# A change to a kernel

A Trainium2 kernel in raw Bass. Each change is traced through the code before it is run; then its result is given, and at the end why.

## The inputs

From the reference program:

~~~python
kernel_name = 'mk_dlrm_tower_d1_rec_r8_8b07ad'
~~~

The reference program's inputs, by name, type and shape:

~~~text
dense_ctx: float32 [2048, 16]
ids: int32 [2048, 39]
tbl_0: float32 [12500, 16]
tbl_1: float32 [1250, 16]
tbl_2: float32 [125000, 16]
tbl_3: float32 [1000, 16]
tbl_4: float32 [125000, 16]
tbl_5: float32 [12500, 16]
tbl_6: float32 [12500, 16]
tbl_7: float32 [1250, 16]
tbl_8: float32 [1250, 16]
tbl_9: float32 [1000, 16]
tbl_10: float32 [1000, 16]
tbl_11: float32 [1000, 16]
tbl_12: float32 [1000, 16]
tbl_13: float32 [1250, 16]
tbl_14: float32 [1250, 16]
tbl_15: float32 [1000, 16]
tbl_16: float32 [125000, 16]
tbl_17: float32 [12500, 16]
tbl_18: float32 [1250, 16]
tbl_19: float32 [1250, 16]
tbl_20: float32 [12500, 16]
tbl_21: float32 [125000, 16]
tbl_22: float32 [125000, 16]
tbl_23: float32 [1000, 16]
tbl_24: float32 [1250, 16]
tbl_25: float32 [1000, 16]
tbl_26: float32 [1000, 16]
tbl_27: float32 [1000, 16]
tbl_28: float32 [1000, 16]
tbl_29: float32 [12500, 16]
tbl_30: float32 [12500, 16]
tbl_31: float32 [1000, 16]
tbl_32: float32 [1000, 16]
tbl_33: float32 [12500, 16]
tbl_34: float32 [125000, 16]
tbl_35: float32 [125000, 16]
tbl_36: float32 [1250, 16]
tbl_37: float32 [1000, 16]
tbl_38: float32 [125000, 16]
W_top1: float32 [272, 512]
b_top1: float32 [512]
W_top2: float32 [512, 256]
b_top2: float32 [256]
W_top3: float32 [256, 1]
L0_rec_w0: float32 [39, 39, 128]
L0_rec_w1: float32 [39, 64, 128]
L0_rec_w2: float32 [39, 64, 128]
L0_rec_b0: float32 [128]
L0_rec_b1: float32 [128]
L0_rec_b2: float32 [128]
~~~

## The kernel

This version passes the check below.

~~~python
import concourse.bass as bass
from concourse import mybir
from contextlib import ExitStack
F32 = mybir.dt.float32
I32 = mybir.dt.int32
F32R = mybir.dt.float32r
ALU = mybir.AluOpType
ACT = mybir.ActivationFunctionType
AXIS = mybir.AxisListType
B, F, D, P = 2048, 39, 16, 128
S = 128
HALF = S // 2
GROUPS = B // P
CHUNKS = 4
CB = P // CHUNKS
N = CB * D
DIAG = 3
T0 = 7
R0 = DIAG * F
R0_LAST = 2 * F
TX = 20
WRAP = 20
COLS = B * D
QUAD = 4
RING = 4
SL0, SLX = -(-T0 // QUAD), TX // QUAD
SLC = SL0 + 2 * SLX
FIRST_TILE = (0, 4, 16, 8, 12)
SPLITS0 = [(0, 0, 2)]
SPLITSX = [(1, 0, 2), (2, 0, 2), (2, 3, 1), (3, 0, 2)]
EARLY = 3
SPLITS_C = len(SPLITS0) + 2 * len(SPLITSX)
PAIR_RING = 2
assert GROUPS and CHUNKS * sum(n == 2 for _, _, n in SPLITS0 + 2 * SPLITSX) % PAIR_RING == 0
SPLIT_TILES = [FIRST_TILE[k] + at + i for k, at, n in SPLITSX for i in range(n) if n == 2]
PLAIN_TILES = [t for t in range(TX - 1) if t not in SPLIT_TILES]
W_SPLITS = len(SPLIT_TILES) + 1
W_ORDER = (1, 2, 0)
X0_DIAG_DMAS, X0_PAIRS_DMAS, ST_DMAS = 2 * DIAG, 3, 4
RAW_DMAS, WEIGHT_DMAS, TOP_DMAS = 4, 8, 6
H1, H2, DENSE = 512, 256, 16
NB = 512
def top_order():
    steps = []
    for n in range(B // NB + 1):
        if n < B // NB:
            steps += [("h1", n, m) for m in range(H1 // P)]
        if n > 0:
            steps += [("h2", n - 1, m) for m in range(H2 // P)] + [("y", n - 1, 0)]
    return steps
TOP_ORDER = top_order()
TOP_STEPS = len(TOP_ORDER)
def last_h1(n):
    return TOP_ORDER.index(("h1", n, H1 // P - 1)) + 1
def build(nc, tables, ids, dense_t, w0f, w0s, w1, w2, b0, b1, b2, wt1, bt1, wt2, bt2, wt3, out):
    xt = nc.dram_tensor("x0_transposed", [F + WRAP, COLS], F32, kind="Internal").ap()
    ctx = ExitStack()
    with ctx:
        def sb(name, shape, dt=F32):
            return ctx.enter_context(nc.sbuf_tensor(name, shape, dt))
        def ps(name):
            return ctx.enter_context(nc.psum_tensor(name, [P, N], F32))
        def sem(name):
            return ctx.enter_context(nc.semaphore(name))
        x0_pairs = [sb(f"x0_pairs{i}", [P, TX, N]) for i in range(2)]
        x0_diag = sb("x0_diag", [P, T0 + 1, N])
        prod = sb("prod", [P, RING, QUAD, N])
        pair_hi = sb("pair_hi", [P, PAIR_RING, 2, N], F32R)
        pair_lo = sb("pair_lo", [P, PAIR_RING, 2, N], F32R)
        half_parts = sb("half_parts", [P, N], F32R)
        xk1 = sb("xk1", [P, N])
        xk2 = sb("xk2", [P, N])
        logit01 = sb("logit01", [P, CB + B])
        logit2 = sb("logit2", [P, CB + B])
        idx = sb("idx", [P, F], I32)
        emb = sb("emb", [P, F * D])
        stage = sb("stage", [P, CHUNKS, D // 2, CB])
        ident = sb("ident", [P, P])
        w0_sb = sb("w0_sb", [P, T0, S])
        w_plain = [sb(f"w{n}_plain", [P, len(PLAIN_TILES), S]) for n in (1, 2)]
        splits = [2, W_SPLITS, W_SPLITS]
        w_hi = [sb(f"w{n}_hi", [P, splits[n], S], F32R) for n in range(3)]
        w_lo = [sb(f"w{n}_lo", [P, splits[n], S], F32R) for n in range(3)]
        wt3_sb = sb("wt3_sb", [P, H2 // P])
        b0_sb = sb("b0_sb", [P, 1])
        b1_sb = sb("b1_sb", [P, 1])
        b2_sb = sb("b2_sb", [P, 1])
        bt1_sb = sb("bt1_sb", [P, H1 // P])
        bt2_sb = sb("bt2_sb", [P, H2 // P])
        w0_swapped = x0_pairs[1][0:R0, 0:2, :].rearrange("p a n -> p (a n)")[:, 0:T0 * S]
        w_raw = [x0_pairs[1][:, 2 + 2 * i:4 + 2 * i, :].rearrange("p a n -> p (a n)")[:, 0:W_SPLITS * S]
                 for i in range(2)]
        w_raw.insert(0, w0_sb[0:R0, 0:2, :].rearrange("p t s -> p (t s)"))
        def top_part(first, n):
            return x0_pairs[0][:, first:first + n, :].rearrange("p a n -> p (a n)")
        wt1a_sb, wt1b_sb, wt1c_sb = top_part(0, 1), top_part(1, 1), top_part(2, 1)[0:DENSE]
        wt2_sb = top_part(3, 2).rearrange("p (t n) -> p t n", n=H2)
        dense_sb = top_part(5, 4)[0:DENSE]
        h2_sb = top_part(9, 4).rearrange("p (i m n) -> p i m n", i=2, n=NB)
        y_sb = top_part(13, 4)[0:1]
        h1_sb = x0_diag[:].rearrange("p (i m) n -> p i m n", i=2)
        z = [ps("z0"), ps("z1"), ps("z2")]
        turned = [ps("turned0"), ps("turned1")]
        direct01 = [ps("direct01_0"), ps("direct01_1")]
        direct2 = ps("direct2")
        top = z + direct01 + [direct2]
        swapped_in = sem("swapped_in")
        raw_in = sem("raw_in")
        w0_summed = sem("w0_summed")
        w_hi_ready = sem("w_hi_ready")
        w_split = sem("w_split")
        weights_in = sem("weights_in")
        top_weights_in = sem("top_weights_in")
        ident_zero = sem("ident_zero")
        ident_ready = sem("ident_ready")
        idx_in = sem("idx_in")
        gather_started = sem("gather_started")
        gathered = sem("gathered")
        turned_ready = sem("turned_ready")
        stage_ready = sem("stage_ready")
        xt_stored = sem("xt_stored")
        x0_diag_in = sem("x0_diag_in")
        x0_pairs_in = [sem(f"x0_pairs_in{i}") for i in range(2)]
        prod_ready = sem("prod_ready")
        hi_ready = sem("hi_ready")
        lo_ready = sem("lo_ready")
        slot_free = sem("slot_free")
        xk_ready = [sem("xk1_ready"), sem("xk2_ready")]
        direct01_ready = sem("direct01_ready")
        direct2_ready = sem("direct2_ready")
        direct01_cleared = sem("direct01_cleared")
        summed01 = sem("summed01")
        summed2 = sem("summed2")
        h_ready = sem("h_ready")
        h_relu = sem("h_relu")
        y_stored = sem("y_stored")
        block = ctx.enter_context(nc.Block())
        @block.sync
        def _(sp):
            sp.dma_start(w0_swapped, w0s).then_inc(swapped_in, 16)
            sp.dma_start(w0_sb[0:R0].rearrange("p t s -> p (t s)"), w0f).then_inc(swapped_in, 16)
            plain = len(PLAIN_TILES)
            for n, w in enumerate((w1, w2)):
                raw = w_raw[n + 1].rearrange("p (t s) -> p t s", s=S)
                sp.dma_start(raw[:, 0:W_SPLITS - 1], w[:, plain:TX - 1]).then_inc(raw_in, 16)
                sp.dma_start(raw[:, W_SPLITS - 1], w[:, TX - 1]).then_inc(raw_in, 16)
            loads = [(w_plain[0][:], w1[:, 0:plain]), (w_plain[1][:], w2[:, 0:plain]),
                     (b0_sb[:], b0), (b1_sb[:], b1), (b2_sb[:], b2),
                     (bt1_sb[:], bt1), (bt2_sb[:], bt2), (wt3_sb[:], wt3)]
            assert len(loads) == WEIGHT_DMAS
            for dst, src in loads:
                sp.dma_start(dst, src).then_inc(weights_in, 16)
            slots_done = sp.alloc_register("slots_done")
            def ahead(value):
                return value if isinstance(value, int) else sp.snap(value)
            def store_group(bt):
                first = ahead(bt * (P * D))
                sp.wait_ge(stage_ready, 2 * (bt + 1))
                cols = xt[:, bass.ds(first, P * D)].rearrange(
                    "f (c e n) -> f c e n", c=CHUNKS, e=2)
                for half in range(2):
                    src = stage[half:2 * F:2].rearrange("p c d b -> p c (d b)")
                    sp.dma_start(cols[0:F, :, half, :], src).then_inc(xt_stored, 16)
                    sp.dma_start(cols[F:F + WRAP, :, half, :], src[0:WRAP]).then_inc(xt_stored, 16)
            def load_chunk(bt, c):
                first = ahead(bt * (P * D) + c * N)
                slots = (bt * CHUNKS + c) * SLC - SLC + SL0 + 1
                if not isinstance(bt, int):
                    sp.reg_mov(slots_done, slots)
                    slots = slots_done
                if c == 0:
                    sp.wait_ge(xt_stored, 16 * ST_DMAS * (bt + 1))
                if not (isinstance(bt, int) and bt == c == 0):
                    sp.wait_ge(prod_ready, slots)
                chunk = xt[:, bass.ds(first, N)]
                for i in range(DIAG):
                    rows = slice(i * F, (i + 1) * F)
                    shifted = bass.AP(tensor=chunk.tensor, offset=chunk[i:i + F].offset,
                                      ap=[[COLS, F], [DIAG * COLS, T0], [1, N]])
                    sp.dma_start(x0_diag[rows, 0:T0, :], shifted).then_inc(x0_diag_in, 16)
                    sp.dma_start(x0_diag[rows, T0, :], chunk[0:F]).then_inc(x0_diag_in, 16)
                buf, loaded = x0_pairs[c % 2], x0_pairs_in[c % 2]
                for half in range(2):
                    src = chunk[half:half + F - 1].rearrange("(t two) n -> t two n", two=2)[:, 0, :]
                    sp.dma_start(buf[half * HALF:(half + 1) * HALF, 0:TX - 1, :],
                                 src.partition_broadcast(HALF)).then_inc(loaded, 16)
                src = chunk[F - 1:F].rearrange("o n -> (o n)")
                sp.dma_start(buf[:, TX - 1, :], src.partition_broadcast(P)).then_inc(loaded, 16)
            def load_top():
                sp.wait_ge(prod_ready, (GROUPS * CHUNKS - 1) * SLC + SL0 + 1)
                loads = [
                    (wt1a_sb[0:HALF], wt1[HALF:P]), (wt1a_sb[HALF:P], wt1[0:HALF]),
                    (wt1b_sb, wt1[P:2 * P]), (wt1c_sb, wt1[2 * P:2 * P + DENSE]),
                    (wt2_sb, wt2.rearrange("(t p) n -> p t n", p=P)), (dense_sb, dense_t),
                ]
                assert len(loads) == TOP_DMAS
                for dst, src in loads:
                    sp.dma_start(dst, src).then_inc(top_weights_in, 16)
            store_group(0)
            sp.wait_ge(w0_summed, 1)
            sp.wait_ge(w_split, 3)
            load_chunk(0, 0)
            def group(bt, last):
                for c in range(CHUNKS):
                    if c == 2 and not last:
                        store_group(bt + 1)
                    if c < CHUNKS - 1:
                        load_chunk(bt, c + 1)
                    elif not last:
                        load_chunk(bt + 1, 0)
                    else:
                        load_top()
            with sp.Fori(0, GROUPS - 1) as bt:
                group(bt, False)
            group(GROUPS - 1, True)
            sp.wait_ge(h_relu, TOP_STEPS)
            sp.dma_start(out, y_sb).then_inc(y_stored, 16)
            sp.wait_ge(y_stored, 16)
        @block.gpsimd
        def _(pool):
            nc.gpsimd.memset(ident[:], 0.0).then_inc(ident_zero, 1)
            pool.wait_ge(ident_zero, 1)
            nc.gpsimd.affine_select(out=ident[:], in_=ident[:], compare_op=ALU.not_equal, fill=1.0,
                                    base=0, pattern=[[-1, P]], channel_multiplier=1
                                    ).then_inc(ident_ready, 1)
            def gather(bt, first):
                if not first:
                    pool.wait_ge(gathered, 16 * F * bt)
                    pool.sem_inc(gather_started, 1)
                pool.dma_start(idx[:], ids[bass.ds(bt * P, P), :]).then_inc(idx_in, 16)
                pool.wait_ge(idx_in, 16 * (bt + 1))
                if not first:
                    pool.wait_ge(turned_ready, 2 * bt)
                pool.sem_inc(gather_started, 1)
                for f in range(F):
                    nc.gpsimd.indirect_dma_start(
                        out=emb[:, f * D:(f + 1) * D], out_offset=None, in_=tables[f],
                        in_offset=bass.IndirectOffsetOnAxis(ap=idx[:, f:f + 1], axis=0),
                    ).then_inc(gathered, 16)
            gather(0, True)
            with pool.Fori(1, GROUPS) as bt:
                gather(bt, False)
        @block.vector
        def _(dve):
            nc.vector.memset(direct01[1][:], 0.0).then_inc(direct01_cleared, 1)
            nc.vector.memset(z[2][:], 0.0).then_inc(summed2, 1)
            dve.sem_inc(slot_free, RING)
            dve.wait_ge(swapped_in, 32)
            w0 = w0_sb[0:R0].rearrange("p t s -> p (t s)")
            nc.vector.tensor_tensor(w0, w0, w0_swapped, ALU.add).then_inc(w0_summed, 1)
            for i, n in enumerate(W_ORDER):
                rows = w_raw[n].shape[0]
                dve.wait_ge(w_hi_ready, i + 1)
                nc.vector.tensor_tensor(w_lo[n][0:rows].rearrange("p t s -> p (t s)"), w_raw[n],
                                        w_hi[n][0:rows].bitcast(F32).rearrange("p t s -> p (t s)"),
                                        ALU.subtract).then_inc(w_split, 1)
            def product(slot, pos, a, xk):
                rows, n = a.shape[0], a.shape[1]
                dve.wait_ge(slot_free, slot + 1)
                nc.vector.tensor_tensor(prod[0:rows, pos % RING, 0:n, :], a,
                                        xk.unsqueeze(1).broadcast_to([rows, n, N]),
                                        ALU.mult).then_inc(prod_ready, 1)
            def low_parts(split, rows, pos, at, n, pair):
                dve.wait_ge(hi_ready, split + 1)
                held = prod[:, pos % RING]
                if n == 1:
                    nc.vector.tensor_tensor(half_parts[HALF:P], held[HALF:P, at, :],
                                            half_parts[HALF:P].bitcast(F32),
                                            ALU.subtract).then_inc(lo_ready, 1)
                else:
                    nc.vector.tensor_tensor(pair_lo[0:rows, pair % PAIR_RING],
                                            held[0:rows, at:at + 2, :],
                                            pair_hi[0:rows, pair % PAIR_RING].bitcast(F32),
                                            ALU.subtract).then_inc(lo_ready, 1)
            def layer(splits, first_tile, tiles, rows, copies, xk, slot, pos, split, pair):
                for k, t in enumerate(first_tile):
                    product(slot + k, pos + k, copies[0:rows, t:min(t + QUAD, tiles), :], xk)
                    for at_slot, at, n in splits:
                        if at_slot == k - 1:
                            low_parts(split, rows, pos + at_slot, at, n, pair)
                            split = split + 1
                            pair += n == 2
                return split, pair
            def layer0(slot, pos, chunk, split, pair):
                dve.wait_ge(x0_diag_in, 16 * X0_DIAG_DMAS * (chunk + 1))
                return layer(SPLITS0, range(0, T0, QUAD), T0, R0, x0_diag, x0_diag[0:R0, T0, :],
                             slot, pos, split, pair)
            def sum01(chunk, c):
                nc.vector.tensor_reduce(logit01[:, bass.ds(chunk * CB, CB)],
                                        direct01[(c - 1) % 2][:].rearrange("p (d b) -> p b d", b=CB),
                                        AXIS.X, ALU.add).then_inc(summed01, 1)
            def sum2(chunk):
                dve.wait_ge(direct2_ready, chunk + 1)
                nc.vector.tensor_reduce(logit2[:, bass.ds(chunk * CB, CB)],
                                        direct2[:].rearrange("p (d b) -> p b d", b=CB),
                                        AXIS.X, ALU.add).then_inc(summed2, 1)
            dve.wait_ge(direct01_cleared, 1)
            layer0(0, 0, 0, 0, 0)
            def group(bt, last):
                pair = 1
                for c in range(CHUNKS):
                    chunk = bt * CHUNKS + c
                    slot, pos = SL0 + chunk * SLC, SL0 + c * SLC
                    split = len(SPLITS0) + chunk * SPLITS_C
                    copies = x0_pairs[c % 2]
                    dve.wait_ge(x0_pairs_in[c % 2],
                                16 * X0_PAIRS_DMAS * (bt * (CHUNKS // 2) + c // 2 + 1))
                    dve.wait_ge(xk_ready[0], chunk + 1)
                    split, pair = layer(SPLITSX, FIRST_TILE, TX, P, copies, xk1[:],
                                        slot, pos, split, pair)
                    slot, pos = slot + SLX, pos + SLX
                    if not (last and c == CHUNKS - 1):
                        split, pair = layer0(slot, pos, chunk + 1, split, pair)
                        slot, pos = slot + SL0, pos + SL0
                    sum2(chunk)
                    dve.wait_ge(direct01_ready, 2 * chunk + 1)
                    sum01(chunk, c)
                    dve.wait_ge(xk_ready[1], chunk + 1)
                    split, pair = layer(SPLITSX, FIRST_TILE, TX, P, copies, xk2[:],
                                        slot, pos, split, pair)
            with dve.Fori(0, GROUPS - 1) as bt:
                group(bt, False)
            group(GROUPS - 1, True)
            dve.wait_ge(direct01_ready, 2 * GROUPS * CHUNKS)
            sum01(GROUPS * CHUNKS, 0)
            sum2(GROUPS * CHUNKS)
        @block.scalar
        def _(act):
            def fill_stage(bt):
                if not (isinstance(bt, int) and bt == 0):
                    act.wait_ge(xt_stored, 16 * ST_DMAS * bt)
                for q in range(2):
                    act.wait_ge(turned_ready, 2 * bt + q + 1)
                    nc.scalar.copy(stage[0:2 * F, :, 4 * q:4 * q + 4, :].rearrange("p c d b -> p d c b"),
                                   turned[q][0:2 * F].rearrange("p (d c b) -> p d c b", d=4, c=CHUNKS)
                                   ).then_inc(stage_ready, 1)
            def round_splits(splits, rows, slot, pos, pair, held_by):
                for k, at, n in splits:
                    act.wait_ge(prod_ready, slot + k + 1)
                    held = prod[0:rows, (pos + k) % RING]
                    if n == 1:
                        nc.scalar.copy(half_parts[:], held[:, at, :]).then_inc(hi_ready, 1)
                    else:
                        act.wait_ge(slot_free, RING + held_by[-PAIR_RING] + 1)
                        nc.scalar.copy(pair_hi[0:rows, pair % PAIR_RING], held[:, at:at + 2, :]
                                       ).then_inc(hi_ready, 1)
                        held_by.append(slot + k)
                        pair += 1
                return pair
            def hand_on(layer, xk, b, slots):
                act.wait_ge(slot_free, RING + slots)
                nc.scalar.activation(xk[0:HALF], z[layer][0:HALF], ACT.Relu, bias=b[0:HALF])
                nc.scalar.activation(xk[HALF:P], z[layer][0:HALF], ACT.Relu, bias=b[0:HALF]
                                     ).then_inc(xk_ready[layer], 1)
            def direct_0(c):
                nc.scalar.activation(direct01[c % 2][HALF:P], z[0][HALF:P], ACT.Relu, bias=b0_sb[HALF:P]
                                     ).then_inc(direct01_ready, 1)
            def direct_2(chunk, slots):
                act.wait_ge(slot_free, RING + slots)
                act.wait_ge(summed2, chunk + 1)
                nc.scalar.activation(direct2[:], z[2][:], ACT.Relu, bias=b2_sb[:]
                                     ).then_inc(direct2_ready, 1)
            act.wait_ge(raw_in, 16 * RAW_DMAS)
            for n in W_ORDER:
                if n == 0:
                    act.wait_ge(w0_summed, 1)
                nc.scalar.copy(w_hi[n][0:w_raw[n].shape[0]].rearrange("p t s -> p (t s)"), w_raw[n]
                               ).then_inc(w_hi_ready, 1)
            act.wait_ge(weights_in, 16 * WEIGHT_DMAS)
            fill_stage(0)
            act.wait_ge(prod_ready, 1)
            nc.scalar.copy(pair_hi[0:R0, 0], prod[0:R0, 0, 0:2, :]).then_inc(hi_ready, 1)
            hand_on(0, xk1, b0_sb, SL0)
            direct_0(0)
            def group(bt, last):
                pair = 1
                before = SL0 + bt * CHUNKS * SLC
                held_by = [before - 3, before - 2]
                for c in range(CHUNKS):
                    chunk = bt * CHUNKS + c
                    slot, pos = SL0 + chunk * SLC, SL0 + c * SLC
                    pair = round_splits(SPLITSX[:EARLY], P, slot, pos, pair, held_by)
                    direct_2(chunk, slot)
                    pair = round_splits(SPLITSX[EARLY:], P, slot, pos, pair, held_by)
                    slot, pos = slot + SLX, pos + SLX
                    if not (last and c == CHUNKS - 1):
                        pair = round_splits(SPLITS0, R0, slot, pos, pair, held_by)
                    hand_on(1, xk2, b1_sb, slot)
                    nc.scalar.activation(direct01[c % 2][0:HALF], z[1][HALF:P], ACT.Relu, bias=b1_sb[HALF:P]
                                         ).then_inc(direct01_ready, 1)
                    if c == 1 and not last:
                        fill_stage(bt + 1)
                    if last and c == CHUNKS - 1:
                        round_splits(SPLITSX, P, slot, pos, pair, held_by)
                    else:
                        slot, pos = slot + SL0, pos + SL0
                        pair = round_splits(SPLITSX[:EARLY], P, slot, pos, pair, held_by)
                        hand_on(0, xk1, b0_sb, slot)
                        act.wait_ge(summed01, chunk + 1)
                        direct_0(c + 1)
                        pair = round_splits(SPLITSX[EARLY:], P, slot, pos, pair, held_by)
            with act.Fori(0, GROUPS - 1) as bt:
                group(bt, False)
            group(GROUPS - 1, True)
            direct_2(GROUPS * CHUNKS, SLC * CHUNKS * GROUPS)
            for step, (kind, n, m) in enumerate(TOP_ORDER):
                act.wait_ge(h_ready, step + 1)
                acc = top[step % len(top)]
                if kind == "h1":
                    nc.scalar.activation(h1_sb[:, n % 2, m, :], acc[:], ACT.Relu,
                                         bias=bt1_sb[:, m:m + 1]).then_inc(h_relu, 1)
                elif kind == "h2":
                    nc.scalar.activation(h2_sb[:, n % 2, m, :], acc[:], ACT.Relu,
                                         bias=bt2_sb[:, m:m + 1]).then_inc(h_relu, 1)
                else:
                    nc.scalar.copy(y_sb[:, n * NB:(n + 1) * NB], acc[0:1, :]).then_inc(h_relu, 1)
        @block.tensor
        def _(pe):
            def transpose_group(bt):
                pe.wait_ge(gathered, 16 * F * (bt + 1))
                if not (isinstance(bt, int) and bt == 0):
                    pe.wait_ge(stage_ready, 2 * bt)
                for d in range(D // 2):
                    ins = nc.tensor.transpose(turned[d // 4][0:2 * F, d % 4 * P:(d % 4 + 1) * P],
                                              emb[:, d:F * D:D // 2], ident[:])
                    if d % 4 == 3:
                        ins.then_inc(turned_ready, 1)
            def layer(n, splits, first_tile, weights, slot, pos, split, pair):
                whole, hi, lo = weights, w_hi[n], w_lo[n]
                last_slot = len(first_tile) - 1
                for k, t in enumerate(first_tile):
                    held = prod[:, (pos + k) % RING]
                    here = [s for s in splits if s[0] == k]
                    places = range(QUAD if n else min(QUAD, T0 - t))
                    plain = [i for i in places if not any(at <= i < at + m for _, at, m in here)]
                    pe.wait_ge(prod_ready, slot + k + 1)
                    for i in plain:
                        if n:
                            rows, w = P, whole[:, PLAIN_TILES.index(t + i), :]
                        else:
                            rows = R0_LAST if t + i == T0 - 1 else R0
                            w = whole[0:rows, t + i, :]
                        ins = nc.tensor.matmul(z[n][:], w, held[0:rows, i, :],
                                               start=(k == 0 and i == plain[0]),
                                               stop=(k == last_slot and not here and i == plain[-1]))
                    for s in here:
                        _, at, m = s
                        pe.wait_ge(lo_ready, split + 1)
                        if m == 1:
                            terms = [(lo[:, W_SPLITS - 1, :], half_parts[:]),
                                     (hi[:, W_SPLITS - 1, :], half_parts[:])]
                        else:
                            terms = []
                            for i in range(2):
                                j = SPLIT_TILES.index(t + at + i) if n else t + at + i
                                rows = P if n else R0
                                p_hi = pair_hi[0:rows, pair % PAIR_RING, i, :]
                                p_lo = pair_lo[0:rows, pair % PAIR_RING, i, :]
                                w_h, w_l = hi[0:rows, j, :], lo[0:rows, j, :]
                                terms += [(w_l, p_hi), (w_h, p_lo), (w_h, p_hi)]
                            pair += 1
                        for i, (w, x) in enumerate(terms):
                            ins = nc.tensor.matmul(z[n][:], w, x, start=False,
                                                   stop=(k == last_slot and s is here[-1]
                                                         and i == len(terms) - 1))
                        split = split + 1
                    ins.then_inc(slot_free, 1)
                return split, pair
            pe.wait_ge(ident_ready, 1)
            transpose_group(0)
            pe.wait_ge(w0_summed, 1)
            pe.wait_ge(w_split, 3)
            pe.wait_ge(weights_in, 16 * WEIGHT_DMAS)
            layer(0, SPLITS0, range(0, T0, QUAD), w0_sb, 0, 0, 0, 0)
            def group(bt, last):
                pair = 1
                for c in range(CHUNKS):
                    chunk = bt * CHUNKS + c
                    slot, pos = SL0 + chunk * SLC, SL0 + c * SLC
                    split = len(SPLITS0) + chunk * SPLITS_C
                    pe.wait_ge(direct01_ready, 2 * chunk + 1)
                    split, pair = layer(1, SPLITSX, FIRST_TILE, w_plain[0], slot, pos, split, pair)
                    slot, pos = slot + SLX, pos + SLX
                    if c == 1 and not last:
                        transpose_group(bt + 1)
                    if not (last and c == CHUNKS - 1):
                        split, pair = layer(0, SPLITS0, range(0, T0, QUAD), w0_sb,
                                            slot, pos, split, pair)
                        slot, pos = slot + SL0, pos + SL0
                    pe.wait_ge(direct2_ready, chunk + 1)
                    split, pair = layer(2, SPLITSX, FIRST_TILE, w_plain[1], slot, pos, split, pair)
            with pe.Fori(0, GROUPS - 1) as bt:
                group(bt, False)
            group(GROUPS - 1, True)
            pe.wait_ge(top_weights_in, 16 * TOP_DMAS)
            pe.wait_ge(summed01, GROUPS * CHUNKS + 1)
            pe.wait_ge(summed2, GROUPS * CHUNKS + 2)
            pe.wait_ge(direct2_ready, GROUPS * CHUNKS + 1)
            for step, (kind, n, m) in enumerate(TOP_ORDER):
                acc = top[step % len(top)]
                if step >= len(top):
                    pe.wait_ge(h_relu, step - len(top) + 1)
                cols, rows = slice(n * NB, (n + 1) * NB), slice(m * P, (m + 1) * P)
                if kind == "h1":
                    terms = [(wt1a_sb[:, rows], logit01[:, CB + n * NB:CB + (n + 1) * NB]),
                             (wt1b_sb[:, rows], logit2[:, CB + n * NB:CB + (n + 1) * NB]),
                             (wt1c_sb[:, rows], dense_sb[:, cols])]
                elif kind == "h2":
                    pe.wait_ge(h_relu, last_h1(n))
                    terms = [(wt2_sb[:, k, rows], h1_sb[:, n % 2, k, :]) for k in range(H1 // P)]
                else:
                    pe.wait_ge(h_relu, step)
                    terms = [(wt3_sb[:, k:k + 1], h2_sb[:, n % 2, k, :]) for k in range(H2 // P)]
                for k, (w, x) in enumerate(terms):
                    ins = nc.tensor.matmul(acc[0:w.shape[1]], w, x, start=(k == 0),
                                           stop=(k == len(terms) - 1))
                ins.then_inc(h_ready, 1)
def kernel(**inputs):
    import numpy as np
    import concourse.bacc as bacc
    from concourse.bass_utils import run_bass_kernel_spmd
    raw = {k: np.asarray(v) for k, v in inputs.items()}
    h = np.arange(F)
    w0 = raw["L0_rec_w0"]
    w0f = np.zeros((R0, T0, S), w0.dtype)
    w0s = np.zeros((R0, T0, S), w0.dtype)
    for j in range(F // 2 + 1):
        t, rows = j // DIAG, slice(j % DIAG * F, (j % DIAG + 1) * F)
        w0f[rows, t] = w0[h, (h + j) % F]
        if j > 0:
            w0s[rows, t] = w0[(h + j) % F, h]
    def by_tile(w):
        rows = w.reshape(F * HALF, S)
        tiles = [rows[t * P:(t + 1) * P] for t in PLAIN_TILES + SPLIT_TILES]
        tiles.append(np.concatenate([rows[(TX - 1) * P:]] * 2))
        return np.ascontiguousarray(np.stack(tiles, axis=1))
    arrays = {f"in_tbl_{f}": raw[f"tbl_{f}"] for f in range(F)}
    arrays.update(
        in_ids=raw["ids"],
        in_dense_t=np.ascontiguousarray(raw["dense_ctx"].T),
        in_w0f=w0f.reshape(R0, T0 * S),
        in_w0s=w0s.reshape(R0, T0 * S),
        in_w1=by_tile(raw["L0_rec_w1"]),
        in_w2=by_tile(raw["L0_rec_w2"]),
        in_b0=raw["L0_rec_b0"].reshape(S, 1),
        in_b1=raw["L0_rec_b1"].reshape(S, 1),
        in_b2=raw["L0_rec_b2"].reshape(S, 1),
        in_wt1=raw["W_top1"],
        in_bt1=np.ascontiguousarray(raw["b_top1"].reshape(H1 // P, P).T),
        in_wt2=raw["W_top2"],
        in_bt2=np.ascontiguousarray(raw["b_top2"].reshape(H2 // P, P).T),
        in_wt3=np.ascontiguousarray(raw["W_top3"].reshape(H2 // P, P).T),
    )
    nc = bacc.Bacc("TRN2", target_bir_lowering=False, num_devices=1)
    aps = {k: nc.dram_tensor(k, a.shape, mybir.dt.from_np(a.dtype), kind="ExternalInput").ap()
           for k, a in arrays.items()}
    out = nc.dram_tensor("out_y", (1, B), F32, kind="ExternalOutput").ap()
    names = ["ids", "dense_t", "w0f", "w0s", "w1", "w2", "b0", "b1", "b2",
             "wt1", "bt1", "wt2", "bt2", "wt3"]
    build(nc, [aps[f"in_tbl_{f}"] for f in range(F)], *(aps["in_" + k] for k in names), out)
    r = run_bass_kernel_spmd(nc, [arrays], core_ids=[0])
    return r.results[0]["out_y"].reshape(B, 1)
~~~

## The check

Each version is built for the chip and then run in the instruction-level simulator with its race detector on. The run must end, and the outputs must be finite and agree with the reference within bounds. A version can fail by a data race, a semaphore race, a deadlock, NaN or inf, wrong values, a read of memory that it has not written, or a refusal by the build. The simulator fills memory that was never written with NaN and refuses most reads of bytes that still belong to an earlier tile.

## Change 1, to the kernel above

~~~diff
--- before.py
+++ after.py
@@ -26,16 +26,18 @@
 SL0, SLX = -(-T0 // QUAD), TX // QUAD
 SLC = SL0 + 2 * SLX
 FIRST_TILE = (0, 4, 16, 8, 12)
-SPLITS0 = [(0, 0, 2)]
-SPLITSX = [(1, 0, 2), (2, 0, 2), (2, 3, 1), (3, 0, 2)]
+SPLITS0 = []
+SPLITSX = [(1, 0, 2), (2, 0, 2), (2, 3, 1), (3, 0, 2), (4, 0, 2)]
 EARLY = 3
 SPLITS_C = len(SPLITS0) + 2 * len(SPLITSX)
+GATHERS_AHEAD = 28
+GATHERS_AT = [list(r) for r in (range(28, 34), range(34, 39), [], range(0, 8), range(8, 13),
+                                range(13, 18), range(18, 23), range(23, 28))]
 PAIR_RING = 2
 assert GROUPS and CHUNKS * sum(n == 2 for _, _, n in SPLITS0 + 2 * SPLITSX) % PAIR_RING == 0
 SPLIT_TILES = [FIRST_TILE[k] + at + i for k, at, n in SPLITSX for i in range(n) if n == 2]
 PLAIN_TILES = [t for t in range(TX - 1) if t not in SPLIT_TILES]
 W_SPLITS = len(SPLIT_TILES) + 1
-W_ORDER = (1, 2, 0)
 X0_DIAG_DMAS, X0_PAIRS_DMAS, ST_DMAS = 2 * DIAG, 3, 4
 RAW_DMAS, WEIGHT_DMAS, TOP_DMAS = 4, 8, 6
 H1, H2, DENSE = 512, 256, 16
@@ -68,8 +70,7 @@
         pair_hi = sb("pair_hi", [P, PAIR_RING, 2, N], F32R)
         pair_lo = sb("pair_lo", [P, PAIR_RING, 2, N], F32R)
         half_parts = sb("half_parts", [P, N], F32R)
-        xk1 = sb("xk1", [P, N])
-        xk2 = sb("xk2", [P, N])
+        direct01 = [sb(f"direct01_{i}", [P, N]) for i in range(2)]
         logit01 = sb("logit01", [P, CB + B])
         logit2 = sb("logit2", [P, CB + B])
         idx = sb("idx", [P, F], I32)
@@ -78,9 +79,8 @@
         ident = sb("ident", [P, P])
         w0_sb = sb("w0_sb", [P, T0, S])
         w_plain = [sb(f"w{n}_plain", [P, len(PLAIN_TILES), S]) for n in (1, 2)]
-        splits = [2, W_SPLITS, W_SPLITS]
-        w_hi = [sb(f"w{n}_hi", [P, splits[n], S], F32R) for n in range(3)]
-        w_lo = [sb(f"w{n}_lo", [P, splits[n], S], F32R) for n in range(3)]
+        w_hi = [sb(f"w{n}_hi", [P, W_SPLITS, S], F32R) for n in (1, 2)]
+        w_lo = [sb(f"w{n}_lo", [P, W_SPLITS, S], F32R) for n in (1, 2)]
         wt3_sb = sb("wt3_sb", [P, H2 // P])
         b0_sb = sb("b0_sb", [P, 1])
         b1_sb = sb("b1_sb", [P, 1])
@@ -88,9 +88,8 @@
         bt1_sb = sb("bt1_sb", [P, H1 // P])
         bt2_sb = sb("bt2_sb", [P, H2 // P])
         w0_swapped = x0_pairs[1][0:R0, 0:2, :].rearrange("p a n -> p (a n)")[:, 0:T0 * S]
-        w_raw = [x0_pairs[1][:, 2 + 2 * i:4 + 2 * i, :].rearrange("p a n -> p (a n)")[:, 0:W_SPLITS * S]
+        w_raw = [x0_pairs[1][:, 2 + 3 * i:5 + 3 * i, :].rearrange("p a n -> p (a n)")[:, 0:W_SPLITS * S]
                  for i in range(2)]
-        w_raw.insert(0, w0_sb[0:R0, 0:2, :].rearrange("p t s -> p (t s)"))
         def top_part(first, n):
             return x0_pairs[0][:, first:first + n, :].rearrange("p a n -> p (a n)")
         wt1a_sb, wt1b_sb, wt1c_sb = top_part(0, 1), top_part(1, 1), top_part(2, 1)[0:DENSE]
@@ -101,9 +100,9 @@
         h1_sb = x0_diag[:].rearrange("p (i m) n -> p i m n", i=2)
         z = [ps("z0"), ps("z1"), ps("z2")]
         turned = [ps("turned0"), ps("turned1")]
-        direct01 = [ps("direct01_0"), ps("direct01_1")]
-        direct2 = ps("direct2")
-        top = z + direct01 + [direct2]
+        xk0 = ps("xk0")
+        xk1, xk2 = ps("xk1"), ps("xk2")
+        top = z + [xk0, xk1, xk2]
         swapped_in = sem("swapped_in")
         raw_in = sem("raw_in")
         w0_summed = sem("w0_summed")
@@ -114,7 +113,7 @@
         ident_zero = sem("ident_zero")
         ident_ready = sem("ident_ready")
         idx_in = sem("idx_in")
-        gather_started = sem("gather_started")
+        waits_held = sem("waits_held")
         gathered = sem("gathered")
         turned_ready = sem("turned_ready")
         stage_ready = sem("stage_ready")
@@ -125,6 +124,7 @@
         hi_ready = sem("hi_ready")
         lo_ready = sem("lo_ready")
         slot_free = sem("slot_free")
+        xk0_ready = sem("xk0_ready")
         xk_ready = [sem("xk1_ready"), sem("xk2_ready")]
         direct01_ready = sem("direct01_ready")
         direct2_ready = sem("direct2_ready")
@@ -141,7 +141,7 @@
             sp.dma_start(w0_sb[0:R0].rearrange("p t s -> p (t s)"), w0f).then_inc(swapped_in, 16)
             plain = len(PLAIN_TILES)
             for n, w in enumerate((w1, w2)):
-                raw = w_raw[n + 1].rearrange("p (t s) -> p t s", s=S)
+                raw = w_raw[n].rearrange("p (t s) -> p t s", s=S)
                 sp.dma_start(raw[:, 0:W_SPLITS - 1], w[:, plain:TX - 1]).then_inc(raw_in, 16)
                 sp.dma_start(raw[:, W_SPLITS - 1], w[:, TX - 1]).then_inc(raw_in, 16)
             loads = [(w_plain[0][:], w1[:, 0:plain]), (w_plain[1][:], w2[:, 0:plain]),
@@ -150,6 +150,7 @@
             assert len(loads) == WEIGHT_DMAS
             for dst, src in loads:
                 sp.dma_start(dst, src).then_inc(weights_in, 16)
+            sums_done = sp.alloc_register("sums_done")
             slots_done = sp.alloc_register("slots_done")
             def ahead(value):
                 return value if isinstance(value, int) else sp.snap(value)
@@ -164,14 +165,16 @@
                     sp.dma_start(cols[F:F + WRAP, :, half, :], src[0:WRAP]).then_inc(xt_stored, 16)
             def load_chunk(bt, c):
                 first = ahead(bt * (P * D) + c * N)
-                slots = (bt * CHUNKS + c) * SLC - SLC + SL0 + 1
+                sums = bt * CHUNKS + c
+                slots = sums * SLC - SLC + SL0 + 1
                 if not isinstance(bt, int):
+                    sp.reg_mov(sums_done, sums)
                     sp.reg_mov(slots_done, slots)
-                    slots = slots_done
+                    sums, slots = sums_done, slots_done
                 if c == 0:
                     sp.wait_ge(xt_stored, 16 * ST_DMAS * (bt + 1))
                 if not (isinstance(bt, int) and bt == c == 0):
-                    sp.wait_ge(prod_ready, slots)
+                    sp.wait_ge(summed2, sums)
                 chunk = xt[:, bass.ds(first, N)]
                 for i in range(DIAG):
                     rows = slice(i * F, (i + 1) * F)
@@ -179,6 +182,8 @@
                                       ap=[[COLS, F], [DIAG * COLS, T0], [1, N]])
                     sp.dma_start(x0_diag[rows, 0:T0, :], shifted).then_inc(x0_diag_in, 16)
                     sp.dma_start(x0_diag[rows, T0, :], chunk[0:F]).then_inc(x0_diag_in, 16)
+                if not (isinstance(bt, int) and bt == c == 0):
+                    sp.wait_ge(prod_ready, slots)
                 buf, loaded = x0_pairs[c % 2], x0_pairs_in[c % 2]
                 for half in range(2):
                     src = chunk[half:half + F - 1].rearrange("(t two) n -> t two n", two=2)[:, 0, :]
@@ -198,7 +203,7 @@
                     sp.dma_start(dst, src).then_inc(top_weights_in, 16)
             store_group(0)
             sp.wait_ge(w0_summed, 1)
-            sp.wait_ge(w_split, 3)
+            sp.wait_ge(w_split, 2)
             load_chunk(0, 0)
             def group(bt, last):
                 for c in range(CHUNKS):
@@ -223,36 +228,75 @@
             nc.gpsimd.affine_select(out=ident[:], in_=ident[:], compare_op=ALU.not_equal, fill=1.0,
                                     base=0, pattern=[[-1, P]], channel_multiplier=1
                                     ).then_inc(ident_ready, 1)
-            def gather(bt, first):
+            def start_group(bt, first):
                 if not first:
                     pool.wait_ge(gathered, 16 * F * bt)
-                    pool.sem_inc(gather_started, 1)
+                    pool.sem_inc(waits_held, 1)
                 pool.dma_start(idx[:], ids[bass.ds(bt * P, P), :]).then_inc(idx_in, 16)
                 pool.wait_ge(idx_in, 16 * (bt + 1))
                 if not first:
                     pool.wait_ge(turned_ready, 2 * bt)
-                pool.sem_inc(gather_started, 1)
-                for f in range(F):
+                pool.sem_inc(waits_held, 1)
+            def gather(fields):
+                for f in fields:
                     nc.gpsimd.indirect_dma_start(
                         out=emb[:, f * D:(f + 1) * D], out_offset=None, in_=tables[f],
                         in_offset=bass.IndirectOffsetOnAxis(ap=idx[:, f:f + 1], axis=0),
                     ).then_inc(gathered, 16)
-            gather(0, True)
-            with pool.Fori(1, GROUPS) as bt:
-                gather(bt, False)
+            def low_parts(pos, split, pair, gathers):
+                pool.wait_ge(gathered, 16 * gathers)
+                for i, (k, at, n) in enumerate(SPLITSX):
+                    pool.wait_ge(hi_ready, split + i + 1)
+                    if i > 0:
+                        pool.wait_ge(lo_ready, split + i)
+                    held = prod[:, (pos + k) % RING]
+                    if n == 1:
+                        nc.gpsimd.tensor_tensor(half_parts[HALF:P], held[HALF:P, at, :],
+                                                half_parts[HALF:P].bitcast(F32),
+                                                ALU.subtract).then_inc(lo_ready, 1)
+                    else:
+                        nc.gpsimd.tensor_tensor(pair_lo[:, pair % PAIR_RING], held[:, at:at + 2, :],
+                                                pair_hi[:, pair % PAIR_RING].bitcast(F32),
+                                                ALU.subtract).then_inc(lo_ready, 1)
+                        pair += 1
+                return pair
+            def group(bt, fields_at):
+                pair, fields_done = 0, GATHERS_AHEAD
+                if isinstance(bt, int) and bt == GROUPS - 1:
+                    fields_done = 0
+                for c in range(CHUNKS):
+                    split = (bt * CHUNKS + c) * SPLITS_C
+                    for layer in range(2):
+                        between = SLX + (SL0 if layers_between(bt, c) else 0)
+                        pair = low_parts(SL0 + c * SLC + layer * between,
+                                         split + layer * len(SPLITSX), pair,
+                                         (bt + 1) * F + fields_done)
+                        fields = fields_at[2 * c + layer]
+                        fields_done += len(fields)
+                        if fields and fields[0] == 0:
+                            start_group(bt + 2, False)
+                        gather(fields)
+            def layers_between(bt, c):
+                return not (isinstance(bt, int) and bt == GROUPS - 1 and c == CHUNKS - 1)
+            start_group(0, True)
+            gather(range(F))
+            start_group(1, False)
+            gather(range(0, GATHERS_AHEAD))
+            with pool.Fori(0, GROUPS - 2) as bt:
+                group(bt, GATHERS_AT)
+            group(GROUPS - 2, GATHERS_AT[:2] + [[]] * (2 * CHUNKS - 2))
+            group(GROUPS - 1, [[]] * (2 * CHUNKS))
         @block.vector
         def _(dve):
             nc.vector.memset(direct01[1][:], 0.0).then_inc(direct01_cleared, 1)
-            nc.vector.memset(z[2][:], 0.0).then_inc(summed2, 1)
             dve.sem_inc(slot_free, RING)
             dve.wait_ge(swapped_in, 32)
             w0 = w0_sb[0:R0].rearrange("p t s -> p (t s)")
             nc.vector.tensor_tensor(w0, w0, w0_swapped, ALU.add).then_inc(w0_summed, 1)
-            for i, n in enumerate(W_ORDER):
-                rows = w_raw[n].shape[0]
-                dve.wait_ge(w_hi_ready, i + 1)
-                nc.vector.tensor_tensor(w_lo[n][0:rows].rearrange("p t s -> p (t s)"), w_raw[n],
-                                        w_hi[n][0:rows].bitcast(F32).rearrange("p t s -> p (t s)"),
+            for n in range(2):
+                dve.wait_ge(w_hi_ready, n + 1)
+                nc.vector.tensor_tensor(w_lo[n][:].rearrange("p t s -> p (t s)"), w_raw[n],
+                                        w_hi[n][:].bitcast(F32).rearrange("p t s -> p (t s)"),
                                         ALU.subtract).then_inc(w_split, 1)
             def product(slot, pos, a, xk):
                 rows, n = a.shape[0], a.shape[1]
@@ -260,31 +304,12 @@
                 nc.vector.tensor_tensor(prod[0:rows, pos % RING, 0:n, :], a,
                                         xk.unsqueeze(1).broadcast_to([rows, n, N]),
                                         ALU.mult).then_inc(prod_ready, 1)
-            def low_parts(split, rows, pos, at, n, pair):
-                dve.wait_ge(hi_ready, split + 1)
-                held = prod[:, pos % RING]
-                if n == 1:
-                    nc.vector.tensor_tensor(half_parts[HALF:P], held[HALF:P, at, :],
-                                            half_parts[HALF:P].bitcast(F32),
-                                            ALU.subtract).then_inc(lo_ready, 1)
-                else:
-                    nc.vector.tensor_tensor(pair_lo[0:rows, pair % PAIR_RING],
-                                            held[0:rows, at:at + 2, :],
-                                            pair_hi[0:rows, pair % PAIR_RING].bitcast(F32),
-                                            ALU.subtract).then_inc(lo_ready, 1)
-            def layer(splits, first_tile, tiles, rows, copies, xk, slot, pos, split, pair):
+            def layer(first_tile, tiles, rows, copies, xk, slot, pos):
                 for k, t in enumerate(first_tile):
                     product(slot + k, pos + k, copies[0:rows, t:min(t + QUAD, tiles), :], xk)
-                    for at_slot, at, n in splits:
-                        if at_slot == k - 1:
-                            low_parts(split, rows, pos + at_slot, at, n, pair)
-                            split = split + 1
-                            pair += n == 2
-                return split, pair
-            def layer0(slot, pos, chunk, split, pair):
-                dve.wait_ge(x0_diag_in, 16 * X0_DIAG_DMAS * (chunk + 1))
-                return layer(SPLITS0, range(0, T0, QUAD), T0, R0, x0_diag, x0_diag[0:R0, T0, :],
-                             slot, pos, split, pair)
+            def layer0(slot, pos, chunk):
+                dve.wait_ge(xk0_ready, chunk + 1)
+                layer(range(0, T0, QUAD), T0, R0, x0_diag, xk0[0:R0], slot, pos)
             def sum01(chunk, c):
                 nc.vector.tensor_reduce(logit01[:, bass.ds(chunk * CB, CB)],
                                         direct01[(c - 1) % 2][:].rearrange("p (d b) -> p b d", b=CB),
@@ -292,32 +317,29 @@
             def sum2(chunk):
                 dve.wait_ge(direct2_ready, chunk + 1)
                 nc.vector.tensor_reduce(logit2[:, bass.ds(chunk * CB, CB)],
-                                        direct2[:].rearrange("p (d b) -> p b d", b=CB),
+                                        z[2][:].rearrange("p (d b) -> p b d", b=CB),
                                         AXIS.X, ALU.add).then_inc(summed2, 1)
             dve.wait_ge(direct01_cleared, 1)
-            layer0(0, 0, 0, 0, 0)
+            layer0(0, 0, 0)
+            nc.vector.memset(z[2][:], 0.0).then_inc(summed2, 1)
             def group(bt, last):
-                pair = 1
                 for c in range(CHUNKS):
                     chunk = bt * CHUNKS + c
                     slot, pos = SL0 + chunk * SLC, SL0 + c * SLC
-                    split = len(SPLITS0) + chunk * SPLITS_C
                     copies = x0_pairs[c % 2]
                     dve.wait_ge(x0_pairs_in[c % 2],
                                 16 * X0_PAIRS_DMAS * (bt * (CHUNKS // 2) + c // 2 + 1))
                     dve.wait_ge(xk_ready[0], chunk + 1)
-                    split, pair = layer(SPLITSX, FIRST_TILE, TX, P, copies, xk1[:],
-                                        slot, pos, split, pair)
+                    layer(FIRST_TILE, TX, P, copies, xk1[:], slot, pos)
                     slot, pos = slot + SLX, pos + SLX
                     if not (last and c == CHUNKS - 1):
-                        split, pair = layer0(slot, pos, chunk + 1, split, pair)
+                        layer0(slot, pos, chunk + 1)
                         slot, pos = slot + SL0, pos + SL0
                     sum2(chunk)
                     dve.wait_ge(direct01_ready, 2 * chunk + 1)
                     sum01(chunk, c)
                     dve.wait_ge(xk_ready[1], chunk + 1)
-                    split, pair = layer(SPLITSX, FIRST_TILE, TX, P, copies, xk2[:],
-                                        slot, pos, split, pair)
+                    layer(FIRST_TILE, TX, P, copies, xk2[:], slot, pos)
             with dve.Fori(0, GROUPS - 1) as bt:
                 group(bt, False)
             group(GROUPS - 1, True)
@@ -352,30 +374,30 @@
                 nc.scalar.activation(xk[0:HALF], z[layer][0:HALF], ACT.Relu, bias=b[0:HALF])
                 nc.scalar.activation(xk[HALF:P], z[layer][0:HALF], ACT.Relu, bias=b[0:HALF]
                                      ).then_inc(xk_ready[layer], 1)
+            def copy_xk0(chunk):
+                act.wait_ge(x0_diag_in, 16 * X0_DIAG_DMAS * (chunk + 1))
+                nc.scalar.copy(xk0[0:R0], x0_diag[0:R0, T0, :]).then_inc(xk0_ready, 1)
             def direct_0(c):
                 nc.scalar.activation(direct01[c % 2][HALF:P], z[0][HALF:P], ACT.Relu, bias=b0_sb[HALF:P]
                                      ).then_inc(direct01_ready, 1)
             def direct_2(chunk, slots):
                 act.wait_ge(slot_free, RING + slots)
                 act.wait_ge(summed2, chunk + 1)
-                nc.scalar.activation(direct2[:], z[2][:], ACT.Relu, bias=b2_sb[:]
+                nc.scalar.activation(z[2][:], z[2][:], ACT.Relu, bias=b2_sb[:]
                                      ).then_inc(direct2_ready, 1)
             act.wait_ge(raw_in, 16 * RAW_DMAS)
-            for n in W_ORDER:
-                if n == 0:
-                    act.wait_ge(w0_summed, 1)
-                nc.scalar.copy(w_hi[n][0:w_raw[n].shape[0]].rearrange("p t s -> p (t s)"), w_raw[n]
+            for n in range(2):
+                nc.scalar.copy(w_hi[n][:].rearrange("p t s -> p (t s)"), w_raw[n]
                                ).then_inc(w_hi_ready, 1)
             act.wait_ge(weights_in, 16 * WEIGHT_DMAS)
             fill_stage(0)
-            act.wait_ge(prod_ready, 1)
-            nc.scalar.copy(pair_hi[0:R0, 0], prod[0:R0, 0, 0:2, :]).then_inc(hi_ready, 1)
+            copy_xk0(0)
             hand_on(0, xk1, b0_sb, SL0)
             direct_0(0)
             def group(bt, last):
-                pair = 1
+                pair = 0
                 before = SL0 + bt * CHUNKS * SLC
-                held_by = [before - 3, before - 2]
+                held_by = [before - 2, before - 1]
                 for c in range(CHUNKS):
                     chunk = bt * CHUNKS + c
                     slot, pos = SL0 + chunk * SLC, SL0 + c * SLC
@@ -384,7 +406,7 @@
                     pair = round_splits(SPLITSX[EARLY:], P, slot, pos, pair, held_by)
                     slot, pos = slot + SLX, pos + SLX
                     if not (last and c == CHUNKS - 1):
-                        pair = round_splits(SPLITS0, R0, slot, pos, pair, held_by)
+                        copy_xk0(chunk + 1)
                     hand_on(1, xk2, b1_sb, slot)
                     nc.scalar.activation(direct01[c % 2][0:HALF], z[1][HALF:P], ACT.Relu, bias=b1_sb[HALF:P]
                                          ).then_inc(direct01_ready, 1)
@@ -426,7 +448,7 @@
                     if d % 4 == 3:
                         ins.then_inc(turned_ready, 1)
             def layer(n, splits, first_tile, weights, slot, pos, split, pair):
-                whole, hi, lo = weights, w_hi[n], w_lo[n]
+                whole, hi, lo = weights, w_hi[n - 1], w_lo[n - 1]
                 last_slot = len(first_tile) - 1
                 for k, t in enumerate(first_tile):
                     held = prod[:, (pos + k) % RING]
@@ -452,11 +474,10 @@
                         else:
                             terms = []
                             for i in range(2):
-                                j = SPLIT_TILES.index(t + at + i) if n else t + at + i
-                                rows = P if n else R0
-                                p_hi = pair_hi[0:rows, pair % PAIR_RING, i, :]
-                                p_lo = pair_lo[0:rows, pair % PAIR_RING, i, :]
-                                w_h, w_l = hi[0:rows, j, :], lo[0:rows, j, :]
+                                j = SPLIT_TILES.index(t + at + i)
+                                p_hi = pair_hi[:, pair % PAIR_RING, i, :]
+                                p_lo = pair_lo[:, pair % PAIR_RING, i, :]
+                                w_h, w_l = hi[:, j, :], lo[:, j, :]
                                 terms += [(w_l, p_hi), (w_h, p_lo), (w_h, p_hi)]
                             pair += 1
                         for i, (w, x) in enumerate(terms):
@@ -469,11 +490,11 @@
             pe.wait_ge(ident_ready, 1)
             transpose_group(0)
             pe.wait_ge(w0_summed, 1)
-            pe.wait_ge(w_split, 3)
+            pe.wait_ge(w_split, 2)
             pe.wait_ge(weights_in, 16 * WEIGHT_DMAS)
             layer(0, SPLITS0, range(0, T0, QUAD), w0_sb, 0, 0, 0, 0)
             def group(bt, last):
-                pair = 1
+                pair = 0
                 for c in range(CHUNKS):
                     chunk = bt * CHUNKS + c
                     slot, pos = SL0 + chunk * SLC, SL0 + c * SLC
@@ -487,7 +508,7 @@
                         split, pair = layer(0, SPLITS0, range(0, T0, QUAD), w0_sb,
                                             slot, pos, split, pair)
                         slot, pos = slot + SL0, pos + SL0
-                    pe.wait_ge(direct2_ready, chunk + 1)
+                    pe.wait_ge(summed2, chunk + 2)
                     split, pair = layer(2, SPLITSX, FIRST_TILE, w_plain[1], slot, pos, split, pair)
             with pe.Fori(0, GROUPS - 1) as bt:
                 group(bt, False)
~~~

### Trace

1. The diff, in order:
- Constants: `SPLITS0` empty, `SPLITSX` gains `(4, 0, 2)`, gather schedule added, `W_ORDER` gone.
- Buffers: `direct01` moves to SBUF; `xk0`, `xk1`, `xk2` are PSUM; `direct2` goes; `w_hi`/`w_lo` for layers 1 and 2 only; `w_raw` views widened.
- Semaphores: `waits_held` replaces `gather_started`; `xk0_ready` added.
- Sync: `load_chunk` waits `summed2` before `x0_diag` and `prod_ready` before `x0_pairs`; `w_split` target 2.
- Pool: low parts interleaved with gathers.
- Vector: low parts removed, layer 0 reads `xk0`, memset of `z[2]` moved, `sum2` reads `z[2]`.
- Scalar: `copy_xk0`, in-place `direct_2`, `held_by` and `pair` starts changed.
- Tensor: indices, `w_split` 2, `summed2` wait before layer 2.

2. Constants. SL0=2, SLX=5, SLC=12, SPLITS_C=10. Split tiles are 4,5,16,17,8,9,12,13, so 11 plain tiles and W_SPLITS=9. The raw load `w[:, plain:TX - 1]` has 19-11=8 tiles, which is W_SPLITS-1. `by_tile` uses the same lists. Pairs per group are 32, even; slots per group are 48, a multiple of 4.

3. Space in bytes per partition: pairs 81920, diag 16384, prod 32768, pair_hi/lo 16384, half_parts 2048, direct01 4096, logits 16640, idx and emb 2652, stage 4096, ident 512, w0 3584, plain 11264, hi/lo 18432, small 44. Sum 210824, under about 208 KiB. Old plain+hi+lo was 13312+16384=29696, and the new total is also 29696. PSUM has 3+2+3=8 banks. `w_raw` needs 1152 columns of 1536, in rows 2-4 and 5-7; `w0_swapped` sits in 0-1, disjoint.

4. Operand legality. Pool reads `prod`, `pair_hi`, `half_parts` and writes `pair_lo`, `half_parts`, all SBUF. A product has one PSUM input (`xk`), inside the limit of one that the Trainium skill's PSUM page gives. ScalarE writes fp32 to `xk0` rows 0:117, exactly the rows read. In-place Relu on `z[2]` is one engine on one bank.

5. Does `summed2` protect `x0_diag`? For load X=1, `summed2` >= 1 is the memset, now after `layer0(0, 0, 0)`. For X=5, >= 5 means sum2(3) finished, which stands after layer0(4) in the vector queue. X=63 needs sum2(61), after layer0(62). The scalar read in `copy_xk0(X-1)` precedes those products through `xk0_ready`. VectorE's queue is FIFO, so `x0_diag` is covered. `x0_pairs` keeps its old `prod_ready` wait.

6. Can an early `x0_diag_in` increment meet a wait? Load X+1 starts only after layer0(X), whose `xk0_ready` follows the scalar wait for 96*(X+1). No overlap.

7. Does the new wait close a cycle? copy_xk0(X) occurs in chunk X-1 and needs diag X, which needs sum2(X-2) of the preceding chunk. Group store bt+1 needs `fill_stage` at c=1, which needs diag and pairs already issued for c=2 or earlier. No cycle appears.

8. `xk0` overwrite: `copy_xk0(chunk + 1)` follows `direct_2(chunk, slot)`, which waits for all slots before layer 1, including layer0(chunk). `xk1` and `xk2` are rewritten after `slot_free` passes all their product slots. No bank is shared between ScalarE and VectorE at that time.

9. `z[2]`: chunk 0: memset makes 1; direct_2(0) waits 1; sum2(0) makes 2; PE layer 2 waits `chunk + 2`=2 and starts. direct_2(1) waits for slots below 14 and `summed2` >= 2. At the end the count is 1+64+1=66, exactly PE's `GROUPS * CHUNKS + 2`. The top banks `xk0`..`xk2` had all product reads consumed by then.

10. Pool gather counts. Prelude: 39, then start_group(1) after `turned_ready` 2, then 28. In group 0 the targets in fields are 67, 73, 78, 78, then start_group(2) and 8 gathers give 86, 91, 96, 101, and after the last 5, 106 = 2*39+28, the next group's start. Group 13 starts group 15. Group 14 adds 6 and 5, reaching 624; group 15 uses fields_done 0, target 16*39=624. Each target is a total of everything issued, so no partial count passes.

11. `emb` and `idx` reuse. start_group(bt+2) waits all gathers through group bt+1 and `turned_ready` 2(bt+2). PE transposes bt+1 in c=1 after layer 1; Pool asks after layer 2's low parts of c=1. The gathers 34..38 that PE needs are issued in c=0. `idx_in` 16*(bt+3) matches the loads. Ordering and progress both hold.

12. Split indices. ScalarE issues five `hi_ready` per layer, ten per chunk; Pool uses `chunk*10 + layer*5 + i + 1`; PE uses the same base. Pool's position for layer 2 is SL0+12c+7, or +5 in the very last chunk, matching PE. Pair starts at 0 on all three engines.

13. Pair ring. With before=50 (bt=1), the previous layer's pair slots are 46,47,48,49; `held_by` is 48, 49. The first copy waits for slot 48 freed, the second 49. At bt=0 they are 0 and 1, freed by layer 0. Pool's write to `pair_lo` follows `hi_ready`, hence that release. `half_parts` recurs at least 5 slots later, while a product at slot s implies s-4 and older freed.

14. Does k=4's split stall? Its copy waits for k=2 freed, which needs Pool's second and third low parts. Pool's `gathered` wait depends only on DMAs. The early copies of the next layer need k=3 and k=4 freed, both already rounded. No deadlock.

15. Pool increments to `lo_ready`: inside a layer `pool.wait_ge(lo_ready, split + i)` orders them; between a layer's fifth and the next layer's first there is no such wait. Could the later one meet PE's wait for the earlier? The skill's PSUM page describes the GpSimdE queue as strict FIFO. The GPSIMD page warns that core k starts N+1 before others finish N, yet each core still takes its share of N first, and an instruction completes only when all eight finish, so N completes no later. No Pool read here takes another core's fresh Pool output.

16. PE groups. Layer 0: i=0..3 and 0..2, start at the first, stop at i=2 of k=1; tile 6 uses 78 rows. Layers 1 and 2: k=4 has plain 14,15 then the split, whose sixth term stops. `w_hi[n - 1]` for n=0 is never used. Layer 0 in plain fp32 loses no precision.

17. `direct01` in SBUF keeps its waits: direct_0(c+1) waits `summed01` >= chunk+1, the read of that same buffer. The memset precedes sum01(0), and its other half is written later only after that.

18. Forecast: no fault found. The riskiest new access is the Pool low parts sharing `prod` and `pair_lo` with PE, closed by `pe.wait_ge(lo_ready, split + 1)` and by ScalarE's `held_by` wait. The remaining doubt is the unwaited Pool increment across layers and the builder's view of float32r output from Pool. A pass is expected.

Verdict before the run: it passes the check (chance of passing: 80 in 100).

### Result

The version passed the check.

## Why change 1 passed

A near version failed with a data race:

~~~text
RaceCondition: Serialization hazard (Pool instruction with Q7 core 4 reading SBUF partitions 64-79 then Pool instruction with Q7 core 0 reading SBUF partitions 64-79): the earlier instruction completes at semaphore $111 >= 1072 and engine Pool has only waited for $111 >= 624 when the current instruction issues; two Q7 cores both reading, or both writing, the same 16 SBUF partitions at the same time can corrupt data and hang the Pool engine (seen on trn2 hardware). Make the Pool engine wait for the earlier instruction's completion before it issues the current one.
Earlier instruction:
[cut]
~~~

From that version to this one:

~~~diff
--- before.py
+++ after.py
@@ -244,7 +244,10 @@
                         in_offset=bass.IndirectOffsetOnAxis(ap=idx[:, f:f + 1], axis=0),
                     ).then_inc(gathered, 16)
-            def low_parts(pos, split, pair):
+            def low_parts(pos, split, pair, gathers):
+                pool.wait_ge(gathered, 16 * gathers)
                 for i, (k, at, n) in enumerate(SPLITSX):
                     pool.wait_ge(hi_ready, split + i + 1)
+                    if i > 0:
+                        pool.wait_ge(lo_ready, split + i)
                     held = prod[:, (pos + k) % RING]
                     if n == 1:
@@ -259,5 +262,7 @@
                 return pair
             def group(bt, fields_at):
-                pair = 0
+                pair, fields_done = 0, GATHERS_AHEAD
+                if isinstance(bt, int) and bt == GROUPS - 1:
+                    fields_done = 0
                 for c in range(CHUNKS):
                     split = (bt * CHUNKS + c) * SPLITS_C
@@ -265,6 +270,8 @@
                         between = SLX + (SL0 if layers_between(bt, c) else 0)
                         pair = low_parts(SL0 + c * SLC + layer * between,
-                                         split + layer * len(SPLITSX), pair)
+                                         split + layer * len(SPLITSX), pair,
+                                         (bt + 1) * F + fields_done)
                         fields = fields_at[2 * c + layer]
+                        fields_done += len(fields)
                         if fields and fields[0] == 0:
                             start_group(bt + 2, False)
~~~

The easy place to break is the Pool subtraction on `half_parts[HALF:P]`. Its operands start at partition 64, so its Q7 core 0 takes partitions 64-79. A Pool instruction starting at partition 0 gives those partitions to core 4. The message states the rule: two cores both reading, or both writing, the same 16 partitions can corrupt data and hang the engine, so Pool must wait for the earlier completion.

The near version's numbers fit `gathered`: 624 = 16*39, the wait in `start_group(1, False)`, and 1072 = 16*67, reached after 28 more gathers. The earlier instruction is likely the last of those, reading `idx`; the later one is likely the first half subtraction. The message, cut as printed here, shows neither.

Here `pool.wait_ge(gathered, 16 * gathers)` opens every `low_parts`, and its first target in group 0 is 67 gathers, exactly 1072. The `fields_done` count keeps the target equal to everything issued: 67, 73, 78, 78, 86, 91, 96, 101.

The other neighbours are the pair subtractions, which start at 0. `pool.wait_ge(lo_ready, split + i)` makes the half one wait for both earlier pairs, and the next pair wait for the half one. No run lacking only that line is shown. Across layers the fifth and first are both pairs, with the same cores on the same partitions, and later gathers start after the half subtraction was waited for.

On a chip. No chip run of this version is shown, and a pass in the simulator leaves that open.

The trace in hindsight. The forecast was right. Step 10 decided most: it recounted every `gathered` target against the gathers issued, the counts the near version's 624 and 1072 turn on. Step 15 saw the `lo_ready` waits but took them only as ordering of increments; it tested stale output, never two cores on the same partitions, and step 4 passed the operands without noting the start at 64. So the reason those waits exist was not reached, and step 18 named a different riskiest access. The run settles, for the build and simulator, both of step 18's doubts: float32r output from Pool and the unwaited increment across layers.

To carry over. When compute moves to Pool with an operand starting at a partition other than 0, map each operand's Q7 cores from its start and check for a completion wait against each other Pool instruction, gathers included, that puts another core on the same 16 partitions, both reading or both writing.
